# A change to a kernel

A Trainium2 kernel in raw Bass. Each change is traced through the code before it is run; then its result is given, and at the end why.

## The inputs

From the reference program:

~~~python
kernel_name = 'mk_seq_postln_d2_jaxref_r8_29ec37'
~~~

The reference program's inputs, by name, type and shape:

~~~text
L0_attn_resid_pre: float32 [8, 256, 128]
L0_attn_W_Q: float32 [16, 128, 64]
L0_attn_b_Q: float32 [16, 64]
L0_attn_W_K: float32 [16, 128, 64]
L0_attn_b_K: float32 [16, 64]
L0_attn_W_V: float32 [16, 128, 64]
L0_attn_b_V: float32 [16, 64]
L0_attn_W_O: float32 [16, 64, 128]
L0_attn_b_O: float32 [128]
L0_attn_ln1_w: float32 [128]
L0_attn_ln1_b: float32 [128]
L0_attn_ln2_w: float32 [128]
L0_attn_ln2_b: float32 [128]
L0_ffn_Wr: float32 [128, 16]
L0_ffn_br: float32 [16]
L0_ffn_W1: float32 [16, 128, 256]
L0_ffn_b1: float32 [16, 256]
L0_ffn_W2: float32 [16, 256, 128]
L0_ffn_b2: float32 [16, 128]
L1_attn_W1: float32 [1, 128]
L1_attn_b1: float32 [128]
L1_attn_W2: float32 [256, 128]
L1_ffn_wqkv: float32 [2, 128, 1536]
L1_ffn_q_scale: float32 [2, 64]
L1_ffn_k_scale: float32 [2, 64]
L1_ffn_wo: float32 [2, 512, 128]
L1_ffn_ln_g: float32 [2, 128]
L1_ffn_ln_b: float32 [2, 128]
L1_ffn_w1: float32 [2, 128, 682]
L1_ffn_b1: float32 [2, 682]
L1_ffn_w2: float32 [2, 341, 128]
L1_ffn_b2: float32 [2, 128]
~~~

## The kernel

This version passes the check below. Parts that the changes do not touch are left out, as marked.

~~~python
import concourse.bass as bass
from concourse import mybir
from contextlib import ExitStack
F32 = mybir.dt.float32
BF16 = mybir.dt.bfloat16
I32 = mybir.dt.int32
ALU = mybir.AluOpType
ACT = mybir.ActivationFunctionType
AX = mybir.AxisListType
P = 128
D = 128
B, S = 8, 256
TB = S // P
NT = B * TB
CH = 4
NC = NT // CH
EPS = 1e-5
H0, DH = 16, 64
PAIRS0 = H0 // 2
SLOTS = B * PAIRS0
WCOLS = 3 * P + 2
NE, HE = 16, 256
KE = HE // P
EROWS = NT * P
TILES = 2 * NT + NE - 1
XB = 6
UP_BANKS, DOWN_BANKS = (2, 3, 6), (4, 5, 7)
WROW = HE + KE
# ... lines 29 to 39 left out
def build_program(nc, A, out):
    with ExitStack() as ctx:
# ... lines 42 to 53 left out
        batch_rows = sb("batch_rows", [P, B])
# ... lines 55 to 62 left out
        steps = sb("steps", [P, TILES])
# ... lines 64 to 67 left out
        w_qkv0 = sb("w_qkv0", [P, PAIRS0, WCOLS])
        w_o0 = sb("w_o0", [P, PAIRS0, D])
# ... lines 70 to 111 left out
        xT = sb("xT", [P, NT * P])
# ... lines 113 to 121 left out
        qkv_in, wo_in, bias_in = sem("qkv_in"), sem("wo_in"), sem("bias_in")
        const_ready = sem("const_ready")
# ... lines 124 to 126 left out
        phase_done = sem("phase_done")
        def apart(eng):
            eng.wait_ge(const_ready, 1)
        def c_count(c, which):
            return min(2 * c + 3, 2 * NC) if which else max(2 * c, 1)
        def end_phase(eng, n):
            eng.drain().then_inc(phase_done, 1)
            eng.wait_ge(phase_done, 4 * n)
        rows_var, rows_rstd, a_xn, a_tr = (sem(n) for n in ("rows_var", "rows_rstd", "a_xn", "a_tr"))
        xn = x3
        bv_wide = acc[:, 0:PAIRS0, :]
        bv_ready = sem("bv_ready")
        bo_ready = sem("bo_ready")
        wst = [from_scratch(WCOLS) for i in range(4)]
        xst = [from_scratch(S) for i in range(4)]
# ... lines 142 to 146 left out
        xsum = from_scratch(B)
        vtot = from_scratch(PAIRS0 * (P + 2))
        outside = sb("outside", [P, SLOTS * 2])
        outsideT = sb("outsideT", [P, P])
        vout = sb("vout", [P, B, D])
# ... lines 152 to 157 left out
        zfill = sb("zfill", [P, NE * EROWS * D // (SLOTS * P)])
        d_fill = sem("d_fill")
        xd = nc.dram_tensor("routed_in", (NE * EROWS, D), F32, kind="Internal").ap()
        xd_fill = xd.rearrange("(g p r) d -> p g (r d)", g=SLOTS, p=P)
        staged = [sem(f"b_staged{i}") for i in range(4)]
        (b_zero, b_qk, b_qksb, b_v, b_vsb, b_s, b_nb, b_e, b_r, b_p, b_t0, b_t1, b_pt0, b_pt1, b_z, b_zsb) = (
# ... lines 164 to 169 left out
        def later(count):
            return not isinstance(count, int) or count > 0
        def run_slots(eng, slot):
# ... lines 173 to 175 left out
            with eng.Fori(0, (full[1] - full[0]) // 4) as i:
# ... lines 177 to 195 left out
        (c_x0, c_top, c_o, c_mid, c_u, c_var, c_rstd, c_x1, c_xtps, c_xt, c_lg, c_sub, c_exp, c_comb,
# ... lines 197 to 200 left out
        w1all = from_big(NE, WROW)
        w2all = from_big(NE, KE, D)
# ... lines 203 to 213 left out
        past = from_scratch(TILES, NE)
        tile_e = from_scratch(TILES)
        tile_c = from_scratch(TILES)
        tile_j = from_scratch(TILES)
# ... lines 218 to 222 left out
        tile_ei = sb("tile_ei", [1, TILES], I32)
        tile_row = sb("tile_row", [1, TILES], I32)
        xtile = [from_scratch(D) for i in range(XB)]
        xtT = [from_scratch(P) for i in range(3)]
        w1s = [from_scratch(WROW) for i in range(3)]
        gE = [from_scratch(KE, P) for i in range(3)]
        otile = [from_scratch(D) for i in range(4)]
        base = x0
        od = nc.dram_tensor("routed_out", (TILES * P, D), F32, kind="Internal").ap()
        x_tile = [sem(f"x_tile{i}") for i in range(XB)]
        o_tile = [sem(f"o_tile{i}") for i in range(4)]
        SELECTED, PLACED, MAPPED, RETURNS = 1, 2, 3, 4
        (d_w, d_b1, d_route, d_rank, d_sent, d_tr, d_xT, d_up, d_g, d_down, d_out) = (
            sem(f"d_{n}") for n in ("w", "b1", "route", "rank", "sent", "tr", "xT", "up", "g", "down", "out"))
# ... lines 237 to 255 left out
        def batch_live(b):
            return 0 <= b < B
        def run_batches(eng, batch):
            for b in range(-3, B):
# ... lines 260 to 270 left out
        hT = two(from_scratch, S)
# ... lines 272 to 286 left out
        hg = from_scratch(3, S)
        UNITS = LAYERS * B
        (f_xc, f_xT, f_hT, f_qk, f_sq, f_rot, f_add, f_ss, f_rk, f_kn, f_rq, f_rq8, f_vps, f_v, f_tr, f_trs,
         f_s, f_nb, f_e, f_p, f_r, f_pp, f_vm, f_t, f_pt0, f_pt1, f_z, f_zsb, f_wo, f_xm, f_sh, f_var, f_rstd, f_hn,
         f_h2ps, f_h2, f_g, f_a, f_gl, f_hg, f_w2, f_x, f_wqk, f_wv, f_wwo, f_wf1, f_wf2) = (
             sem(f"f_{n}") for n in (
                 "xc", "xT", "hT", "qk", "sq", "rot", "add", "ss", "rk", "kn", "rq", "rq8", "vps", "v", "tr",
                 "trs", "s", "nb", "e", "p", "r", "pp", "vm", "t", "pt0", "pt1", "z", "zsb", "wo", "xm", "sh", "var", "rstd",
                 "hn", "h2ps", "h2", "g", "a", "gl", "hg", "w2", "x", "wqk", "wv", "wwo", "wf1", "wf2"))
        layer_in = sem("layer_in")
        h_out = sem("h_out")
        def live(m):
            return not isinstance(m, int) or 0 <= m < UNITS
        def hidden_bank(half_, c):
            return bank(7)[0:FCH[c][1], c * S:(c + 1) * S] if c < 2 else bank(6)[0:FCH[c][1], half_ * S:(half_ + 1) * S]
        def layer1_load(load, la, parts):
            if "qk" in parts:
                load(wqkv1[:, 0:2 * INNER], A["L1_ffn_wqkv"][la, :, 0:2 * INNER])
            if "v" in parts:
                load(wqkv1[:, 2 * INNER:], A["L1_ffn_wqkv"][la, :, 2 * INNER:])
            if "o" in parts:
                load(wo1[:], A["L1_ffn_wo"][la].rearrange("(a p) d -> p a d", p=P))
            if "f1" in parts:
                load(wf1[:], A["L1_ffn_w1"][la])
            if "f2" in parts:
                load(wf2[:, 0:2, :], A["L1_ffn_w2"][la, 0:256, :].rearrange("(c p) d -> p c d", p=P))
                load(wf2[0:HID - 256, 2, :], A["L1_ffn_w2"][la, 256:HID, :])
                load(wf2[HID - 256:HID - 255, 2, :], A["L1_ffn_b2"][la:la + 1, :])
        def one(name):
            return A[name].rearrange("(a d) -> a d", a=1)
        def run_steps(eng, step, after=None):
            full = (2, UNITS - 4)
            for n in range(-3, full[0]):
                step(n, n % 2)
            with eng.Fori(0, (full[1] - full[0]) // 2) as i:
                for s in range(2):
                    step(i * 2 + (full[0] + s), s)
            for n in range(full[1], UNITS + 2):
                step(n, n % 2)
                if after:
                    after(n - full[1])
            if after:
                after(2 * NC - 2)
                after(2 * NC - 1)
        out_sem = sem("out_sem")
        N_ROWS = (6, 17)
        block = ctx.enter_context(nc.Block())
        @block.sync
        def _(sp_):
            sp_.dma_start(x0[:], A["L0_attn_resid_pre"].rearrange("b (t p) d -> p (b t) d", p=P)).then_inc(x_in, 16)
            sp_.wait_ge(rows_zero, 1)
            for r, src_ in ((R_LN1W, one("L0_attn_ln1_w")), (R_LN1B, one("L0_attn_ln1_b")), (R_CB1, one("L1_attn_b1"))):
                sp_.dma_start(vrows[0][r:r + 1, :], src_).then_inc(rows_in[0], 16)
            for r, name in ((R_BQ, "Q"), (R_BK, "K"), (R_BV, "V")):
                sp_.dma_start(vrows[0][r:r + PAIRS0, :], A[f"L0_attn_b_{name}"].rearrange("(a two) k -> a (two k)", two=2)
                              ).then_inc(rows_in[0], 16)
            for j, name in enumerate("QKV"):
                for h in range(2):
                    o = j * P + h * DH
                    sp_.dma_start(w_qkv0[:, :, o:o + DH],
                                  A[f"L0_attn_W_{name}"].rearrange("(a two) d k -> two d a k", two=2)[h]).then_inc(qkv_in, 16)
            sp_.dma_start(w_o0[:], A["L0_attn_W_O"].rearrange("h k d -> (h k) d").rearrange("(a p) d -> p a d", p=P)
                          ).then_inc(wo_in, 16)
            sp_.dma_start(bo_all[:], A["L0_attn_b_O"].partition_broadcast(P)).then_inc(bias_in, 16)
            sp_.dma_start(ln2b[:], A["L0_attn_ln2_b"].partition_broadcast(P)).then_inc(bias_in, 16)
            sp_.wait_ge(rows_zero, 2)
            def rows(r, n, src, w=P):
                sp_.dma_start(vrows[1][r:r + n, 0:w], src).then_inc(rows_in[1], 16)
            rows(R_B1, NE * KE, A["L0_ffn_b1"].rearrange("e (k p) -> (e k) p", p=P))
            for la in range(LAYERS):
                rows(R_LV + LV * la, 1, A["L1_ffn_ln_g"][la:la + 1, :])
                rows(R_LV + LV * la + 1, 1, A["L1_ffn_ln_b"][la:la + 1, :])
                for half in range(2):
                    for c, (o, w) in enumerate(FCH):
                        rows(R_LV + LV * la + 2 + 3 * half + c, 1,
                             A["L1_ffn_b1"][la:la + 1, half * HID + o:half * HID + o + w], w)
            def load(dst, src):
                sp_.dma_start(dst, src).then_inc(w_in, 16)
            load(ln2w[:], A["L0_attn_ln2_w"].partition_broadcast(P))
            load(w_r[:], A["L0_ffn_Wr"])
            load(br[:], A["L0_ffn_br"].partition_broadcast(P))
            load(b2e[:], A["L0_ffn_b2"])
            load(w1c[:], A["L1_attn_W1"].rearrange("a d -> (a d)").partition_broadcast(P))
            load(w2c[:], A["L1_attn_W2"].rearrange("(a p) d -> p a d", p=P))
            load(tab[:], A["tables"].rearrange("j (t p) k -> p j t k", p=P))
            for j, name in enumerate(("q", "k")):
# ... lines 373 to 415 stand in the diff
            n_in = [32]
            def second(dst, src_):
                sp_.dma_start(dst, src_).then_inc(layer_in, 16)
                n_in[0] += 16
            for ready in (f_wqk, f_wv, f_wwo, f_wf1, f_wf2):
                sp_.sem_inc(ready, B)
            sp_.wait_ge(f_rot, 4 * B)
            second(rotc[:], rot[:, 1])
            layer1_load(second, 1, ("qk",))
            sp_.wait_ge(layer_in, n_in[0])
            sp_.sem_inc(f_wqk, B)
            sp_.wait_ge(f_vps, 2 * B)
            layer1_load(second, 1, ("v",))
            sp_.wait_ge(layer_in, n_in[0])
            sp_.sem_inc(f_wv, B)
            sp_.wait_ge(f_wo, B)
            layer1_load(second, 1, ("o",))
            sp_.wait_ge(layer_in, n_in[0])
            sp_.sem_inc(f_wwo, B)
            sp_.wait_ge(f_hg, B)
            second(lv[:], vec[:, R_LV + LV:R_LV + 2 * LV])
            layer1_load(second, 1, ("f1",))
            sp_.wait_ge(layer_in, n_in[0])
            sp_.sem_inc(f_wf1, B)
            sp_.wait_ge(f_w2, B)
            layer1_load(second, 1, ("f2",))
            sp_.wait_ge(layer_in, n_in[0])
            sp_.sem_inc(f_wf2, B)
            outc = out.rearrange("b (t p) d -> p (b t) d", p=P)
            for c in range(NC):
                sp_.wait_ge(h_out, c + 1)
                sp_.dma_start(outc[:, c * CH:(c + 1) * CH, :], x5[:, c * CH:(c + 1) * CH, :]).then_inc(out_sem, 16)
            sp_.wait_ge(out_sem, 16 * NC)
        @block.gpsimd
        def _(pool):
            pool.memset(mhalf[:], -0.5)
            pool.memset(least[:], 1e-24)
            pool.memset(onecol[:], 1.0)
            pool.memset(ident[:], 0.0)
            pool.memset(causal[:], 1.0)
            pool.memset(band[:], 0.0)
            pool.memset(shift[:], 0.0)
            pool.memset(carry[:], 0.0)
            pool.memset(batch_rows[:], 1.0)
            pool.drain()
            pool.affine_select(out=ident[:], in_=ident[:], compare_op=ALU.not_equal, fill=1.0, base=0,
                               pattern=[[-1, P]], channel_multiplier=1)
            pool.affine_select(out=causal[:], in_=causal[:], compare_op=ALU.is_ge, fill=0.0, base=0,
                               pattern=[[-1, P]], channel_multiplier=1)
            pool.affine_select(out=band[:], in_=band[:], compare_op=ALU.is_ge, fill=NEG, base=0,
                               pattern=[[0, TB], [-1, P]], channel_multiplier=1)
            pool.affine_select(out=shift[:], in_=shift[:], compare_op=ALU.not_equal, fill=1.0, base=1,
                               pattern=[[-1, P]], channel_multiplier=1)
            pool.affine_select(out=carry[:], in_=carry[:], compare_op=ALU.not_equal, fill=1.0,
                               base=-(P - 1), pattern=[[-1, P]], channel_multiplier=1)
            pool.drain()
            pool.affine_select(out=band[:], in_=band[:], compare_op=ALU.is_ge, fill=NEG, base=WIN,
                               pattern=[[0, TB], [1, P]], channel_multiplier=-1)
            pool.drain()
            pool.memset(band[0:WIN, 1, WIN:P], 0.0)
            pool.drain()
            pool.affine_select(out=band[0:WIN, 1, WIN:P], in_=band[0:WIN, 1, WIN:P], compare_op=ALU.is_ge, fill=NEG,
                               base=0, pattern=[[1, WIN]], channel_multiplier=-1)
            pool.tensor_copy(identb[:], ident[:])
            pool.affine_select(out=batch_rows[:], in_=batch_rows[:], compare_op=ALU.is_ge, fill=0.0, base=0,
                               pattern=[[-H0, B]], channel_multiplier=1)
            pool.drain()
            pool.affine_select(out=batch_rows[:], in_=batch_rows[:], compare_op=ALU.is_ge, fill=0.0, base=H0 - 1,
                               pattern=[[H0, B]], channel_multiplier=-1)
            pool.memset(lower[:], 1.0)
            pool.memset(ones[:], 1.0)
            pool.memset(within[:], 1.0)
            pool.iota(ebase[:], [[EROWS, NE]], base=0, channel_multiplier=0, allow_small_or_imprecise_dtypes=True)
            pool.iota(steps[:], [[1, TILES]], base=0, channel_multiplier=0, allow_small_or_imprecise_dtypes=True)
            pool.drain()
            pool.memset(within[:, :, 0], 0.0)
            pool.affine_select(out=lower[:], in_=lower[:], compare_op=ALU.is_ge, fill=0.0, base=-1,
                               pattern=[[1, P]], channel_multiplier=-1)
            pool.drain().then_inc(const_ready, 1)
            for c in range(NC):
                pool.wait_ge(rows_var, c + 1)
                pool.tensor_tensor(rstd[:, c, :], ve[:, c, :], mhalf[:, 0:CH], ALU.pow).then_inc(rows_rstd, 1)
            end_phase(pool, 1)
            pool.wait_ge(bo_ready, 1)
            pool.wait_ge(bias_in, 32)
            def bias_add(c):
                y = x0[:, c * CH:(c + 1) * CH, :]
                pool.tensor_tensor(x3[:, c * CH:(c + 1) * CH, :], y, bo_all[:].unsqueeze(1).to_broadcast([P, CH, D]),
                                   ALU.add)
            def ln2_add(c):
                y = x0[:, c * CH:(c + 1) * CH, :]
                return pool.tensor_tensor(y, y, ln2b[:].unsqueeze(1).to_broadcast([P, CH, D]), ALU.add)
            def normalise(g, s, t):
                pool.wait_ge(b_r, g * 2 + t + 1)
                n = P if t == 0 else S
                y = pr[s][:, t, :, 0:n]
                pool.tensor_tensor(y, y, rs[s][:, t, :].unsqueeze(2).to_broadcast([P, 2, n]), ALU.mult).then_inc(b_p, 1)
            def outside_probs(g, s):
                pool.tensor_tensor(outside[:, bass.ds(g * 2, 2)], pr[s][:, 0, :, P], rs[s][:, 0, :], ALU.mult)
            def slot(g, r, q):
                s = r % 2
                if isinstance(g, int) and g in (-4, -3):
                    bias_add(2 * g + 8)
                    bias_add(2 * g + 9)
                    pool.drain()
                if slot_live(g + 2): normalise(g + 2, s, 0)
                if slot_live(g + 2): outside_probs(g + 2, s)
                if slot_live(g + 2): normalise(g + 2, s, 1)
                if isinstance(g, int) and g in (-1, 0, 1):
                    ln2_add(g + 1)
                if isinstance(g, int) and g == SLOTS - 1:
                    ln2_add(NC - 1)
                    pool.drain().then_inc(c_x0, 1)
            run_slots(pool, slot)
            end_phase(pool, 2)
            pool.memset(top2[:], -1.0)
            pool.drain().then_inc(c_top, 1)
            def ln_rstd(c, which):
                k = 2 * (c % 2) + which
                pool.tensor_tensor(rstd[:, k, :], ve[:, k, :], mhalf[:, 0:CH], ALU.pow).then_inc(c_rstd, 1)
            for q in range(NC + 1):
                if q < NC:
                    pool.wait_ge(c_mid, q + 1)
                    pool.tensor_tensor(uC[q % 2], mid[q % 2], x0[:, q * CH:(q + 1) * CH, :], ALU.add).then_inc(c_u, 1)
                    pool.wait_ge(c_var, c_count(q, 0))
                    ln_rstd(q, 0)
                if q >= 1:
                    pool.wait_ge(c_var, c_count(q - 1, 1))
                    ln_rstd(q - 1, 1)
            pool.wait_ge(d_route, PLACED)
            pool.wait_ge(d_fill, SLOTS * 16)
            for t in range(NT):
                for k in range(2):
                    pool.indirect_dma_start(out=xd, out_offset=bass.IndirectOffsetOnAxis(ap=sloti[:, k, t:t + 1], axis=0),
                                            in_=acc[:, t, :], in_offset=None).then_inc(d_sent, 16)
            pool.wait_ge(d_route, RETURNS)
            for i in range(4):
                pool.wait_ge(o_tile[i], 16 * len(range(i, TILES, 4)))
            def gather(b):
                for t in range(b * TB, (b + 1) * TB):
                    for k in range(2):
                        pool.indirect_dma_start(out=got[k][t], out_offset=None, in_=od,
                                                in_offset=bass.IndirectOffsetOnAxis(ap=backi[:, k, t:t + 1], axis=0)
# ... lines 559 to 564 stand in the diff
            def inverse_norm0(b):
                pool.wait_ge(e_mq, b + 1)
                pool.tensor_tensor(rn[b % 2][:], mq[b % 2][:], mhalf[:, 0:TB], ALU.pow).then_inc(e_rn, 1)
            def end_rstd(b):
                pool.wait_ge(e_yvar, b + 1)
                pool.tensor_tensor(rstd[:, 2 + b % 2, 0:TB], ve[:, 2 + b % 2, 0:TB], mhalf[:, 0:TB],
                                   ALU.pow).then_inc(e_yrstd, 1)
            def batch(b):
                if batch_live(b + 3): norm_rstd(b + 3)
                if batch_live(b): end_rstd(b)
                if batch_live(b + 3): inverse_norm0(b + 3)
# ... lines 576 to 586 stand in the diff
                if later(m):
                    pool.wait_ge(f_xT, m)
                apart(pool)
                pool.tensor_copy(xc[:], stream[:, bass.ds(m * TB, TB), :]).then_inc(f_xc, 1)
            def add_rot(m, s, i):
                j, t = 1 - i // 2, i % 2
                if later(m * 4 - 4):
                    pool.wait_ge(f_tr, m * 4 - 4)
                pool.wait_ge(f_rot, m * 4 + i + 1)
                pool.tensor_tensor(qk[s][t][:, j * INNER:(j + 1) * INNER], t1[i % 2], t2[i % 2],
                                   ALU.add).then_inc(f_add, 1)
            def inverse_norm(m, j):
                pool.wait_ge(f_ss, m * 2 + 2 - j)
                if j == 0 and later(m):
                    pool.wait_ge(f_rq8, m)
                o = rqk[:, :, j * H1:(j + 1) * H1]
                pool.tensor_tensor(o, ss[:, :, j * H1:(j + 1) * H1], half, ALU.pow).then_inc((f_rq, f_rk)[j], 1)
            def scale_keys(m, s):
                pool.drain()
                if live(m - 1):
                    values_there(m - 1)
                for t in range(TB):
                    kk = qk[s][t][:, INNER:].rearrange("p (h k) -> p h k", h=H1)
                    last = pool.tensor_tensor(kk, kk, rqk[:, t, H1:].unsqueeze(2).to_broadcast([P, H1, DH]), ALU.mult)
                last.then_inc(f_kn, 1)
            def ln_rstd(m):
                pool.wait_ge(f_var, m + 1)
                pool.tensor_tensor(rstd[:, 0, 0:TB], ve[:, 0, 0:TB], mhalf[:, 0:TB], ALU.pow).then_inc(f_rstd, 1)
            def normalise1(m, a):
                pool.wait_ge(f_r, m * 2 + a // 2 + 1)
                pool.tensor_tensor(p1[a % 2], p1[a % 2], rs1[a % 2].unsqueeze(3).to_broadcast([P, 2, TB, P]),
                                   ALU.mult).then_inc(f_pp, 1)
            def values_there(m):
                pool.wait_ge(f_v, m * 2 + 2)
                if later(m * 4 - 4):
                    pool.wait_ge(f_z, m * 4 - 4)
            def window_values(s):
                pool.tensor_copy(vmid[s][0:WIN, :], v1[s][0:WIN, 1, :])
                pool.drain()
                pool.tensor_copy(vmid[s][WIN:P, :], v1[s][WIN:P, 0, :])
                pool.drain().then_inc(f_vm, 1)
            def step(n, s):
                if live(n): normalise1(n, 1)
                if live(n - 1): ln_rstd(n - 1)
                if live(n + 2): add_rot(n + 2, s, 0)
                if live(n + 3): copy_x(n + 3)
                if live(n + 2): add_rot(n + 2, s, 1)
                if live(n + 2): inverse_norm(n + 2, 1)
                if live(n): normalise1(n, 3)
                if live(n + 2): scale_keys(n + 2, s)
                elif live(n + 1): values_there(n + 1)
                if live(n + 1): window_values(1 - s)
                if live(n + 2): add_rot(n + 2, s, 2)
                if live(n + 2): add_rot(n + 2, s, 3)
                if live(n + 2): inverse_norm(n + 2, 0)
            def end_rstd1(k):
                if k % 2 == 0:
                    return
                c = k // 2
                pool.wait_ge(rows_var, NC + c + 1)
                pool.tensor_tensor(rstd[:, 2 + c % 2, :], ve[:, 2 + c % 2, :], mhalf[:, 0:CH],
                                   ALU.pow).then_inc(rows_rstd, 1)
            run_steps(pool, step, end_rstd1)
        @block.scalar
        def _(act):
            act.wait_ge(vec_ps, 1)
            act.activation(vec[:, 0:R_B1], bank(7)[:, 0:R_B1], ACT.Copy)
            act.drain()
            act.activation(w_qkv0[:, :, 3 * P], vec[:, R_BQ:R_BQ + PAIRS0], ACT.Copy, scale=DH ** -0.5)
            act.activation(w_qkv0[:, :, 3 * P + 1], vec[:, R_BK:R_BK + PAIRS0], ACT.Copy)
            act.activation(bv_wide, vec[:, R_BV:R_BV + PAIRS0].unsqueeze(2).to_broadcast([P, PAIRS0, P]),
                           ACT.Copy).then_inc(bv_ready, 1)
            for c in range(NC):
                act.wait_ge(a_tr, c + 1)
                act.activation(xT[:, c * CH * P:(c + 1) * CH * P], bank(c), ACT.Identity,
                               scale=vec[:, R_LN1W:R_LN1W + 1], bias=vec[:, R_LN1B:R_LN1B + 1])
            end_phase(act, 1)
            def qk_out(g, r):
                s = r % 2
                act.wait_ge(b_qk, g + 1)
                if later(g - 1):
                    act.wait_ge(b_s, g - 1)
                act.activation(qT[s][:], bank(6)[:, 0:S], ACT.Identity, bias=wst[r][:, 3 * P:3 * P + 1],
                               scale=DH ** -0.5)
                act.activation(kT[s][:], bank(6)[:, S:2 * S], ACT.Identity,
                               bias=wst[r][:, 3 * P + 1:3 * P + 2]).then_inc(b_qksb, 1)
            def expo(g, s, t):
                act.wait_ge(b_nb, g + 1)
                if later(g - 1):
# ... lines 676 to 681 left out
            def probs_out(g):
                act.wait_ge(b_t0, g + 1)
                if later(g):
# ... lines 685 to 697 left out
            act.wait_ge(c_o, NC)
            act.activation(w1all[:, :, HE:WROW], vec[:, R_B1:R_B1 + NE * KE].rearrange("p (e k) -> p e k", k=KE),
                           ACT.Copy).then_inc(d_b1, 1)
            for c in range(NC):
                act.wait_ge(c_xtps, c + 1)
                act.activation(xT[:, c * CH * P:(c + 1) * CH * P], bank(4 + c % 2), ACT.Copy).then_inc(c_xt, 1)
# ... lines 704 to 710 left out
            for c in range(NC):
                comb_out(c)
            def gelu(j):
# ... lines 714 to 716 left out
                for kt in range(KE):
                    last = act.activation(gE[j % 3][:, kt, :], bank(UP_BANKS[j % 3])[:, kt * P:(kt + 1) * P], ACT.Gelu,
                                          bias=w1s[j % 3][:, HE + kt:HE + kt + 1])
                last.then_inc(d_g, 1)
            for j in range(TILES):
# ... lines 722 to 756 left out
            act.wait_ge(const_ready, 2)
            def shift_in(m, s):
                act.wait_ge(f_xT, m + 1)
                if later(m - 1):
                    act.wait_ge(f_vps, m * 2 - 2)
                act.activation(hT[s][0:64, :], bank(5)[0:64, 0:S], ACT.Copy)
                act.activation(hT[s][64:P, 1:S], bank(5)[64:P, 0:S - 1], ACT.Copy).then_inc(f_hT, 1)
            def square(m, i):
                act.wait_ge(f_qk, m * 4 + i + 1)
                if later(m * 4 + i - 1):
                    act.wait_ge(f_rot, m * 4 + i - 1)
                act.activation(sq1[i % 2], bank(4), ACT.Square).then_inc(f_sq, 1)
            def value_out(m, s, t):
                act.wait_ge(f_vps, m * 2 + t + 1)
                if later(m * 4 - 4):
                    act.wait_ge(f_z, m * 4 - 4)
                act.activation(v1[s][:, t, :], bank(4 + t), ACT.Copy).then_inc(f_v, 1)
            def turned_out(m, s, u):
                act.wait_ge(f_tr, m * 4 + u + 1)
                if later(m * 4 - 4):
# ... lines 777 to 783 left out
            def expo(m, s, a):
                act.wait_ge(f_nb, m * 4 + a + 1)
                if later(m * 4 + a - 1):
# ... lines 787 to 798 left out
            def z_out(m, s, a):
                act.wait_ge(f_z, m * 4 + a + 1)
                if later(m - 1):
# ... lines 802 to 808 left out
            def gelus(m):
                act.wait_ge(f_g, m + 1)
                if later(m):
# ... lines 812 to 841 left out
        def _(pe):
            pe.wait_ge(const_ready, 1)
            pe.wait_ge(rows_in[0], 16 * N_ROWS[0])
            pe.transpose(bank(7)[:, 0:P], vrows[0][:], ident[:]).then_inc(vec_ps, 1)
            for c in range(NC):
# ... lines 847 to 853 left out
            for a in range(PAIRS0):
                mm = pe.matmul(bank(5)[:, 0:D], bv_wide[:, a, :], w_o0[:, a, :],
                               start=(a == 0), stop=(a == PAIRS0 - 1))
            mm.then_inc(bo_ps, 1)
            pe.wait_ge(b_zero, 1)
            pe.wait_ge(qkv_in, 6 * 16)
            pe.wait_ge(outside_dve, XSUM)
            for a in range(PAIRS0):
                mm = pe.matmul(bank(4)[:, a * B:(a + 1) * B], w_qkv0[:, a, 2 * P:3 * P], xsum, start=True, stop=True)
            mm.then_inc(outside_pe, 1)
            def values_out():
                pe.wait_ge(outside_dve, VDIAG)
                for a in range(PAIRS0):
                    mm = pe.matmul(bank(5)[:, 0:D], vtot[:, a * P:(a + 1) * P], w_o0[:, a, :],
                                   start=(a == 0), stop=(a == PAIRS0 - 1))
                mm.then_inc(outside_pe, 1)
            def project(g, r, turn):
                pe.wait_ge(staged[r], (turn + 1) * 32)
                if later(g):
                    pe.wait_ge(b_qksb, g)
                for j in range(2):
                    mm = pe.matmul(bank(6)[:, j * S:(j + 1) * S], wst[r][:, j * P:(j + 1) * P], xst[r][:],
                                   start=True, stop=True)
                mm.then_inc(b_qk, 1)
            def project_v(g, r):
                if isinstance(g, int) and g == 0:
                    pe.wait_ge(outside_dve, VOUT)
                if later(g - 1):
                    pe.wait_ge(b_pt0, g - 1)
                    pe.wait_ge(b_pt1, g - 1)
                if later(g):
                    pe.wait_ge(b_vsb, g)
                for t in range(TB):
                    mm = pe.matmul(v_bank(t), xst[r][:, t * P:(t + 1) * P], wst[r][:, 2 * P:3 * P],
                                   start=True, stop=True, skip_group_check=True)
                mm.then_inc(b_v, 1)
            def scores(g, s):
                pe.wait_ge(b_qksb, g + 1)
                if later(g - 1):
# ... lines 893 to 907 left out
            def values(g, r):
                pe.wait_ge(b_pt0, g + 1)
                pe.wait_ge(b_pt1, g + 1)
                if later(g):
# ... lines 912 to 928 left out
            def attn_out0(c):
                if c >= 2:
                    pe.wait_ge(c_mid, c - 1)
                else:
                    pe.wait_ge(b_qksb, SLOTS)
                    pe.wait_ge(b_zsb, (CH // TB * PAIRS0, SLOTS)[c])
                for t in range(CH):
                    b, o = (c * CH + t) // TB, (t % TB) * P
                    for a in range(PAIRS0):
                        mm = pe.matmul(bank(6 + c % 2)[:, t * P:(t + 1) * P], zT[:, b * PAIRS0 + a, o:o + P],
                                       w_o0[:, a, :], start=(a == 0), stop=(t % TB == 1 and a == PAIRS0 - 1))
# ... lines 940 to 943 left out
                mm.then_inc(c_o, 1)
# ... lines 945 to 960 left out
            for c in range(2, NC):
                attn_out0(c)
            def logits(c):
                pe.wait_ge(c_xt, c + 1)
                for t in range(c * CH, (c + 1) * CH):
                    mm = pe.matmul(bank(2)[:, t * NE:(t + 1) * NE], xT[:, t * P:(t + 1) * P], w_r[:],
                                   start=True, stop=True)
                mm.then_inc(c_lg, 1)
            for c in range(NC):
# ... lines 970 to 972 left out
            logits(NC - 1)
# ... lines 974 to 988 left out
            pe.wait_ge(d_route, SELECTED)
# ... lines 990 to 993 left out
            for c in range(NC + 1):
                if c < NC:
# ... lines 996 to 998 left out
            def turn_tile(j):
                pe.wait_ge(x_tile[j % XB], 16 * (j // XB + 1))
                if j >= 2:
                    pe.wait_ge(d_xT, j - 1)
                pe.transpose(bank(j % 2)[:, 0:P], xtile[j % XB], ident[:]).then_inc(d_tr, 1)
            def up(j):
# ... lines 1005 to 1007 left out
                for kt in range(KE):
# ... lines 1009 to 1011 left out
            def down(j):
                pe.wait_ge(d_g, j + 1)
                if j >= 3:
                    pe.wait_ge(d_out, j - 2)
                for kt in range(KE):
                    mm = pe.matmul(bank(DOWN_BANKS[j % 3])[:, 0:D], gE[j % 3][:, kt, :],
                                   w2all[:, bass.ds(experts[j], 1), kt, :], start=(kt == 0), stop=(kt == KE - 1))
                mm.then_inc(d_down, 1)
            pe.wait_ge(d_route, MAPPED)
            experts = [pe.value_load(tile_ei[0:1, j:j + 1]) for j in range(TILES)]
            pe.wait_ge(d_w, 3 * 16)
            pe.wait_ge(c_acc, NC)
# ... lines 1024 to 1026 left out
            for j in range(TILES):
                if j + 2 < TILES:
                    turn_tile(j + 2)
                if j + 1 < TILES:
                    up(j + 1)
                down(j)
            pe.wait_ge(d_out, TILES)
# ... lines 1034 to 1073 left out
            pe.wait_ge(const_ready, 2)
            def turn_x(m):
                pe.wait_ge(f_xc, m + 1)
                if later(m):
                    pe.wait_ge(f_hT, m)
                if later(m - 1):
# ... lines 1080 to 1083 left out
            def project1(m, s, i):
# ... lines 1085 to 1087 left out
                if later(m * 4 + i):
                    pe.wait_ge(f_rot, m * 4 + i)
                if i == 1 and later(m):
                    pe.wait_ge(f_v, m * 2 - 1)
                j, t = 1 - i // 2, i % 2
                pe.matmul(bank(4), hT[s][:, t * P:(t + 1) * P], wqkv1[:, j * INNER:(j + 1) * INNER],
                          start=True, stop=True).then_inc(f_qk, 1)
            def project_v(m, s, t):
# ... lines 1096 to 1098 left out
                else:
                    if later(m):
# ... lines 1101 to 1103 left out
                pe.matmul(bank(4 + t), hT[s][:, t * P:(t + 1) * P], wqkv1[:, 2 * INNER:],
# ... lines 1105 to 1125 left out
            def scores1(m, s, a):
                if a % 2 == 0:
                    pe.wait_ge(f_trs, m * 4 + a + 2)
                if later(m * 4 + a):
# ... lines 1130 to 1148 left out
            def turn_probs1(m, a):
                pe.wait_ge((f_p, f_pp)[a % 2], m * 2 + a // 2 + 1)
                if later(m * 4 + a - 1):
# ... lines 1152 to 1168 left out
            def attn_out(m, s):
                pe.wait_ge(f_wwo, m + 1)
                pe.wait_ge(f_zsb, m * 4 + 4)
                if later(m):
# ... lines 1173 to 1190 left out
            def hidden(m, half_):
                if half_ == 1:
                    pe.wait_ge(f_wf1, m + 1)
                    pe.wait_ge(f_h2, m + 1)
                    pe.wait_ge(f_x, m + B)
# ... lines 1196 to 1201 left out
            def ffn_out(m):
                pe.wait_ge(f_wf2, m + 1)
                pe.wait_ge(f_hg, m + 1)
                for t in range(TB):
                    for c in range(3):
                        w = P if c < 2 else HID - 255
                        mm = pe.matmul(bank(7)[:, t * P:(t + 1) * P], hg[0:w, c, t * P:(t + 1) * P],
# ... lines 1209 to 1242 left out
        def _(dve):
# ... lines 1244 to 1259 left out
            for c in range(NC + 1):
                if c < NC:
# ... lines 1262 to 1267 left out
            dve.memset(zfill[:], 0.0)
            for s in range(2):
                dve.memset(scores_of(s)[:, :, P:S], 0.0)
            dve.drain().then_inc(b_zero, 1)
# ... lines 1272 to 1274 left out
            dve.tensor_reduce(xsum, xT[:].rearrange("p (b t n) -> p b t n", b=B, t=TB)[:, :, 1, :], AX.X, ALU.add
# ... lines 1276 to 1279 left out
            for h in range(2):
                rows = slice(h * DH, (h + 1) * DH)
                dve.tensor_copy(vtot[rows].rearrange("p (a n) -> p a n", n=P + 2)[:, :, h:h + P - 2:H0],
                                bank(4)[rows, 0:PAIRS0 * B].rearrange("p (a b) -> p a b", a=PAIRS0))
# ... lines 1284 to 1289 left out
            def inverse_sums(g, s, t):
                dve.wait_ge(b_e, g * 2 + t + 1)
                if later(g - 1):
                    dve.wait_ge(b_p, g * 2 - 2)
                dve.reciprocal(rs[s][:, t, :], sm[s][:, 2 * t:2 * t + 2]).then_inc(b_r, 1)
            def probs_out(g):
                dve.wait_ge(b_t1, g + 1)
                if later(g):
# ... lines 1298 to 1310 left out
            def v_out(g, r):
                dve.wait_ge(b_v, g + 1)
                if later(g - 3):
                    dve.wait_ge(b_z, g - 3)
                dve.tensor_copy(vS[r][:], psum[:, 4:6, 3 * P:4 * P]).then_inc(b_vsb, 1)
            def slot(g, r, q):
# ... lines 1317 to 1325 left out
                if isinstance(g, int) and g == -3:
                    dve.wait_ge(outside_pe, VPROJ)
                    dve.tensor_tensor(vout[:], bank(5)[:, 0:D].unsqueeze(1).to_broadcast([P, B, D]),
                                      batch_rows[:].unsqueeze(2).to_broadcast([P, B, D]), ALU.mult).then_inc(outside_dve, 1)
# ... lines 1330 to 1342 left out
            def mid_stats(c):
                dve.wait_ge(c_o, c + 1)
# ... lines 1345 to 1364 left out
            for c in range(NC):
                if c + 1 < NC:
# ... lines 1367 to 1370 left out
            post_apply(NC - 1)
            bc = lambda v: v.unsqueeze(2).to_broadcast([P, NT, NE])
            dve.wait_ge(c_top, 1)
            dve.wait_ge(c_lg, NC)
# ... lines 1375 to 1399 left out
            dve.drain().then_inc(d_route, 1)
# ... lines 1401 to 1424 left out
            dve.drain().then_inc(d_route, 1)
# ... lines 1426 to 1434 left out
            dve.tensor_scalar(tile_j[0:1, :], cum[0:1, NE - 1:NE].to_broadcast([1, TILES]), -1.0, None, ALU.add)
# ... lines 1436 to 1438 left out
            c1 = cum[0:1, :].unsqueeze(1).to_broadcast([1, TILES, NE])
            dve.tensor_tensor(past[0:1], c1, tile_j[0:1, :].unsqueeze(2).to_broadcast([1, TILES, NE]), ALU.is_le)
# ... lines 1441 to 1454 left out
            dve.tensor_copy(tile_row[:], tile_c[0:1, :])
            dve.drain().then_inc(d_route, 1)
# ... lines 1457 to 1470 left out
            dve.drain().then_inc(d_route, 1)
# ... lines 1472 to 1480 left out
            for c in range(NC):
# ... lines 1482 to 1485 left out
            dve.wait_ge(d_b1, 1)
            dve.wait_ge(d_w, 3 * 16)
            experts = [dve.value_load(tile_ei[0:1, j:j + 1]) for j in range(TILES)]
            def take_weights(j):
                if j >= 3:
                    dve.wait_ge(d_g, j - 2)
                dve.tensor_copy(w1s[j % 3], w1all[:, bass.ds(experts[j], 1), :].rearrange("p a n -> p (a n)"))
            def take_tile(j):
                dve.wait_ge(d_tr, j + 1)
# ... lines 1495 to 1497 left out
            def out_tile(j):
                dve.wait_ge(d_down, j + 1)
                if j >= 4:
                    dve.wait_ge(o_tile[j % 4], 16 * (j // 4))
                dve.tensor_copy(otile[j % 4], bank(DOWN_BANKS[j % 3])[:, 0:D]).then_inc(d_out, 1)
# ... lines 1503 to 1505 left out
            for j in range(1, TILES + 2):
                if j < TILES:
# ... lines 1508 to 1510 left out
                if j + 1 < TILES:
# ... lines 1512 to 1562 left out
            dve.wait_ge(const_ready, 2)
            dve.sem_inc(f_x, B)
            def rotate(m, i):
                j, t = 1 - i // 2, i % 2
                dve.wait_ge(f_sq, m * 4 + i + 1)
                if i % 2 == 0 and later(m):
# ... lines 1569 to 1571 left out
                if later(m * 4 + i - 1):
# ... lines 1573 to 1595 left out
            def normalise1(m, a):
                k = a % 2
                dve.wait_ge(f_e, m * 4 + a + 1)
                if a % 2:
                    if later(m * 2 + a // 2):
# ... lines 1601 to 1609 left out
            def residual_mid(m, s):
                dve.wait_ge(f_wo, m + 1)
                dve.tensor_tensor(xm[s][:], stream[:, bass.ds(m * TB, TB), :],
                                  bank(6)[:, 0:S].rearrange("p (t d) -> p t d", t=TB), ALU.add).then_inc(f_xm, 1)
            def residual_out(m, s):
                dve.wait_ge(f_w2, m + 1)
                dve.tensor_tensor(stream[:, bass.ds(m * TB + NT, TB), :], xm[s][:],
# ... lines 1617 to 1624 left out
            def gate(m):
                dve.wait_ge(f_a, m + 1)
                if later(m):
                    dve.wait_ge(f_w2, m)
                for c, (o, w) in enumerate(FCH):
                    last = dve.scalar_tensor_tensor(hg[0:w, c, :], hidden_bank(0, c), lv[0:w, 2 + c:3 + c],
# ... lines 1631 to 1653 left out
            def finish(k):
                c = k // 2
                x5c = x5[:, c * CH:(c + 1) * CH, :]
                if k % 2:
                    dve.wait_ge(rows_rstd, NC + c + 1)
# ... lines 1659 to 1666 left out
_INS = ['L0_attn_resid_pre', 'L0_attn_W_Q', 'L0_attn_b_Q', 'L0_attn_W_K', 'L0_attn_b_K', 'L0_attn_W_V',
        'L0_attn_b_V', 'L0_attn_W_O', 'L0_attn_b_O', 'L0_attn_ln1_w', 'L0_attn_ln1_b', 'L0_attn_ln2_w',
        'L0_attn_ln2_b', 'L0_ffn_Wr', 'L0_ffn_br', 'L0_ffn_W1', 'L0_ffn_b1', 'L0_ffn_W2', 'L0_ffn_b2',
# ... lines 1670 to 1685 left out
def kernel(**inputs):
# ... lines 1687 to 1690 left out
    arrays, A = {}, {}
    for name in _INS + ["tables"]:
        a = rotary_tables() if name == "tables" else np.ascontiguousarray(inputs[name])
        arrays[f"in_{name}"] = a
        A[name] = nc.dram_tensor(f"in_{name}", a.shape, mybir.dt.from_np(a.dtype), kind="ExternalInput").ap()
    out = nc.dram_tensor("out_0", (B, S, D), F32, kind="ExternalOutput").ap()
    build_program(nc, A, out)
    r = run_bass_kernel_spmd(nc, [arrays], core_ids=[0])
    return r.results[0]["out_0"]
~~~

## The check

Each version is built for the chip and then run in the instruction-level simulator with its race detector on. The run must end, and the outputs must be finite and agree with the reference within bounds. A version can fail by a data race, a semaphore race, a deadlock, NaN or inf, wrong values, a read of memory that it has not written, or a refusal by the build. The simulator fills memory that was never written with NaN and refuses most reads of bytes that still belong to an earlier tile.

## Change 1, to the kernel above

~~~diff
--- before.py
+++ after.py
@@ -373,43 +373,7 @@
                 load(qks[:, j], A[f"L1_ffn_{name}_scale"].rearrange("a b -> (a b)").partition_broadcast(P)
                      .rearrange("p (a b) -> p a b", a=LAYERS))
             layer1_load(load, 0, ("qk", "v", "o", "f1", "f2"))
-            sp_.wait_ge(phase_done, 4)
-            sp_.wait_ge(qkv_in, 6 * 16)
-            sp_.wait_ge(b_zero, 1)
-            def stage(b, a, g, s):
-                if later(g - 3):
-                    sp_.wait_ge(b_v, g - 3)
-                    sp_.wait_ge(b_qksb, g - 3)
-                sp_.dma_start(wst[s][:], w_qkv0[:, a, :]).then_inc(staged[s], 16)
-                sp_.dma_start(xst[s][:], xT[:, bass.ds(b * S, S)]).then_inc(staged[s], 16)
-                sp_.dma_start(xd_fill[:, bass.ds(g, 1), :].rearrange("p a n -> p (a n)"), zfill[:]).then_inc(d_fill, 16)
-            for a in range(PAIRS0):
-                stage(0, a, a, a % 4)
-            with sp_.Fori(1, B) as b:
-                with sp_.Fori(0, PAIRS0 // 4) as pp:
-                    for r in range(4):
-                        stage(b, pp * 4 + r, b * PAIRS0 + pp * 4 + r, r)
-            sp_.wait_ge(c_o, NC)
-            sp_.dma_start(w1all[:, :, 0:HE], A["L0_ffn_W1"].rearrange("e d h -> d e h")).then_inc(d_w, 16)
-            for k in range(KE):
-                sp_.dma_start(w2all[:, :, k, :], A["L0_ffn_W2"].rearrange("e (k p) d -> k p e d", p=P)[k]
-                              ).then_inc(d_w, 16)
-            sp_.wait_ge(d_route, MAPPED)
-            rows_of = [sp_.value_load(tile_row[0:1, j:j + 1]) for j in range(TILES)]
-            sp_.wait_ge(d_sent, 2 * NT * 16)
-            def fetch(j):
-                if j >= XB:
-                    sp_.wait_ge(d_tr, j - XB + 1)
-                sp_.dma_start(xtile[j % XB], xd[bass.ds(rows_of[j], P), :]).then_inc(x_tile[j % XB], 16)
-            def put(j):
-                sp_.wait_ge(d_out, j + 1)
-                sp_.dma_start(od[j * P:(j + 1) * P, :], otile[j % 4]).then_inc(o_tile[j % 4], 16)
-            for j in range(TILES + XB):
-                if j < TILES:
-                    fetch(j)
-                if j >= XB:
-                    put(j - XB)
-            sp_.wait_ge(phase_done, 12)
+            sp_.wait_ge(d_b1, 1)
             sp_.dma_start(lv[:], vec[:, R_LV:R_LV + LV]).then_inc(layer_in, 16)
             sp_.dma_start(rotc[:], rot[:, 0]).then_inc(layer_in, 16)
             sp_.wait_ge(layer_in, 32)
@@ -559,6 +523,11 @@
                                                 ).then_inc(got_in[b % 6], 16)
             gather(0)
             gather(1)
+            for s in range(2):
+                pool.memset(hT[s][64:P, 0:1], 0.0)
+                pool.drain()
+            pool.memset(hg[64:P, 2, :], 1.0)
+            pool.drain().then_inc(const_ready, 1)
             def norm_rstd(b):
                 pool.wait_ge(e_var, b + 1)
                 pool.tensor_tensor(rstd[:, b % 2, 0:TB], ve[:, b % 2, 0:TB], mhalf[:, 0:TB], ALU.pow).then_inc(e_rstd, 1)
@@ -576,11 +545,6 @@
                 if batch_live(b + 5): gather(b + 5)
             run_batches(pool, batch)
             end_phase(pool, 3)
-            for s in range(2):
-                pool.memset(hT[s][64:P, 0:1], 0.0)
-                pool.drain()
-            pool.memset(hg[64:P, 2, :], 1.0)
-            pool.drain().then_inc(const_ready, 1)
             half = mhalf[:].rearrange("p (t h) -> p t h", t=TB)
             def copy_x(m):
                 pool.wait_ge(f_x, m + 1)
~~~

### Trace

1. The diff, hunk by hunk.
 - Hunk 1 (sync queue): removes the waits on `phase_done` 4, `qkv_in` 96 and `b_zero`; all `stage(...)` calls (DMAs into `wst`, `xst`, `xd_fill`, with increments of `staged[0..3]` and `d_fill`); the wait on `c_o`; the loads of `w1all` and `w2all` (`d_w`); the wait on `d_route`, the `value_load`s of `tile_row`, the wait on `d_sent`; `fetch`/`put` (`x_tile`, `o_tile`); and the wait on `phase_done` 12. One line replaces them: `sp_.wait_ge(d_b1, 1)`.
 - Hunk 2 (pool queue): adds, after `gather(1)`, memsets of `hT[s][64:P, 0:1]` and `hg[64:P, 2, :]` and the drain that increments `const_ready`.
 - Hunk 3 (pool queue): removes the same lines from after `end_phase(pool, 3)`.

2. Does the removed block exist elsewhere on another queue? The diff has three hunks, and only hunk 1 touches these DMAs. The second hunk header, `@@ -559,6 +523,11 @@`, is offset by exactly 36 lines, which is the net removal of hunk 1 (43 lines to 7). So no insertion stands between hunk 1 and hunk 2. The third header, `-576,11 +545,6`, is offset by 31, which is -36 plus the 5 lines added. It removes 5, leaving a net -36, and no hunk follows. The scalar, tensor and vector blocks come later in the file and are unchanged.

3. Who else increments `staged`? The names are created in `staged = [sem(f"b_staged{i}") for i in range(4)]`. The only printed increments are in the removed `stage`: two DMAs of 16 each per slot, so 32 per turn. The consumer stands in the tensor block: `pe.wait_ge(staged[r], (turn + 1) * 32)` in `project`. For slot g=0, r=0, turn=0 the wait needs 32. With the block gone, `staged[0]` stays at 0.
 Could an omitted line increment it? The omitted lines belong to the version before the change, where `stage` already supplied exactly 32 per turn: 16 turns per ring slot, 64 slots over 4. A second producer would let the wait be met before the stage DMAs landed. The visible count matches the threshold on its own, so an additional producer is not indicated.

4. Does the tensor queue get as far as `project(0, ...)`? Before it stand `pe.wait_ge(b_zero, 1)`, `pe.wait_ge(qkv_in, 6 * 16)` and `pe.wait_ge(outside_dve, XSUM)`.
 `b_zero` comes from the vector queue's `dve.drain().then_inc(b_zero, 1)`, untouched. `qkv_in` comes from six sync DMAs, 3 names by 2 halves, each 16, making 96; they stand before the removed block. The XSUM increment is on the vector queue after its `tensor_reduce` of `xT`, whose writer is the scalar queue in phase 1. The scalar needs `vec_ps` and `a_tr`; none of these depends on the removed lines.
 Phase 1 ends with `phase_done` at 4, reached by the increments of `end_phase`; the printed callers include pool and act. The sync queue only waited on `phase_done` in the removed lines, so it was not one of the counted engines. Phase 1 therefore closes as before, and the tensor queue arrives at the first `project`.

5. What then stops? `project` with g=0 blocks on `staged[0] >= 32`. Its matmul would give `.then_inc(b_qk, 1)`; this never comes, so the scalar's `act.wait_ge(b_qk, g + 1)` in `qk_out` blocks. No `b_qksb` follows, so no `scores`. On the vector queue `dve.wait_ge(b_v, g + 1)` could not be met either, because `project_v` runs on the tensor queue behind the stuck wait. On the pool queue `normalise` waits at `pool.wait_ge(b_r, g * 2 + t + 1)`, which needs the vector's reciprocal after `b_e`, which needs the scalar's `expo`. All four compute queues stop in phase 2.

6. Does the sync queue's new wait release anything? `sp_.wait_ge(d_b1, 1)` needs the scalar's activation into `w1all[:, :, HE:WROW]`, which stands after `act.wait_ge(c_o, NC)`. `c_o` is incremented by `attn_out0` on the tensor queue, for which the first chunks wait on `b_qksb` 64 (`SLOTS`). The scalar is stuck in phase 2, so `d_b1` stays 0 and the sync queue stops as well. All five queues wait, with nothing in flight to wake them.

7. Could something else fail before that stop? The sync loads ahead of the removed block are unchanged. `sp_.dma_start(lv[:], vec[...])` and the rest now sit behind `d_b1`, which never fires, so their possible hazards (reading `vec` or `rot`, loading `lv` while phase 3 still runs) are never met. The pool's work before phase 2, `bias_add`, needs `bo_ready` and `bias_in` 32, both still supplied. The unwritten `wst` and `xst` would be read by `project`, but its semaphore wait precedes the matmul, so the unwritten bytes are not reached. The scalar's bias read of `wst[r]` lies behind `b_qk`. No NaN is consumed.

8. Had the queues gone on, would the later removals matter? `pool.wait_ge(d_fill, SLOTS * 16)` needs 1024 and gets 0; `pe.wait_ge(d_w, 3 * 16)` and `dve.wait_ge(d_w, 3 * 16)` need 48 and get 0; `pe.wait_ge(x_tile[j % XB], ...)` and the pool's `o_tile` waits lose every producer as well. Each is a further stop of the same kind.

9. What of the moved memsets? `hT` and `hg` come from `from_scratch`, as do `xtile`, `w1s`, `gE` and `otile`, so an overlay is conceivable; the offsets are in omitted lines. In program order they follow the pool's waits on `o_tile`, which are never met, so the question is not reached. `memset` on GpSimd to SBUF is legal, and the `const_ready` count still goes from 1 to 2 in source order.

10. Does the build object first? `xd` would be scattered into by the pool and no longer read by `fetch`; `rows_of` and `tile_row` merely lose a reader. `fetch`, `put` and `stage` are local to the sync function and are not referenced from another printed block. `n_in = [32]` still matches the two retained `layer_in` DMAs. No new operand appears beyond a wait on an existing semaphore. Nothing printed suggests a refusal; whether the builder checks for a wait without an increment is the same finding under the same heading of waiting for ever.

11. Weighing. The first fault met, on every schedule, is `pe.wait_ge(staged[r], (turn + 1) * 32)` at g=0 with no producer left. It precedes any read of unstaged data and any hazard of the moved memsets. The waits on `d_fill`, `d_w`, `x_tile` and `o_tile` would follow in the same way. The forecast is a hang in the attention phase of layer 0. Removing all the attention staging and the expert weight and tile traffic while keeping what consumes them could look like a cut-down probe, but the consumers remain whole and the new wait on `d_b1` and the moved memsets look like a real attempt to start the layer-1 loads earlier.

Verdict before the run: it deadlocks (chance of passing: 2 in 100).

### Result

The version deadlocked.

~~~text
DeadlockException: Deadlock detected!
simulate(): machine quiescent with 30 timeline(s) still parked — deadlock:
  core 0 I-1006: parked on SemWait { wait: SyncWait { sync_type: semaphore, id: 127, ant_name: Some("b_qk"), wait_mode: sem_ge_imm, wait_value: Some(1), wait_reg: None }, receive_overhead_ns: 8 }
  core 0 I-104: parked on SemWait { wait: SyncWait { sync_type: semaphore, id: 171, ant_name: Some("d_b1"), wait_mode: sem_ge_imm, wait_value: Some(1), wait_reg: None }, receive_overhead_ns: 0 }
  core 0 I-212: parked on SemWait { wait: SyncWait { sync_type: semaphore, id: 134, ant_name: Some("b_r"), wait_mode: sem_ge_imm, wait_value: Some(1), wait_reg: None }, receive_overhead_ns: 35 }
[cut]
~~~

## Trying a fix

Steps 5 and 6 found it: `b_qk` parked at 1 is `qk_out`, starved by `project` behind `staged[0]`; `d_b1` parked at 1 is the sync queue's new wait. The message is cut. The removed producers must return before that wait, which then replaces only `phase_done` 12.

~~~diff
--- before.py
+++ after.py
@@ -374,4 +374,40 @@
                      .rearrange("p (a b) -> p a b", a=LAYERS))
             layer1_load(load, 0, ("qk", "v", "o", "f1", "f2"))
+            sp_.wait_ge(phase_done, 4)
+            sp_.wait_ge(qkv_in, 6 * 16)
+            sp_.wait_ge(b_zero, 1)
+            def stage(b, a, g, s):
+                if later(g - 3):
+                    sp_.wait_ge(b_v, g - 3)
+                    sp_.wait_ge(b_qksb, g - 3)
+                sp_.dma_start(wst[s][:], w_qkv0[:, a, :]).then_inc(staged[s], 16)
+                sp_.dma_start(xst[s][:], xT[:, bass.ds(b * S, S)]).then_inc(staged[s], 16)
+                sp_.dma_start(xd_fill[:, bass.ds(g, 1), :].rearrange("p a n -> p (a n)"), zfill[:]).then_inc(d_fill, 16)
+            for a in range(PAIRS0):
+                stage(0, a, a, a % 4)
+            with sp_.Fori(1, B) as b:
+                with sp_.Fori(0, PAIRS0 // 4) as pp:
+                    for r in range(4):
+                        stage(b, pp * 4 + r, b * PAIRS0 + pp * 4 + r, r)
+            sp_.wait_ge(c_o, NC)
+            sp_.dma_start(w1all[:, :, 0:HE], A["L0_ffn_W1"].rearrange("e d h -> d e h")).then_inc(d_w, 16)
+            for k in range(KE):
+                sp_.dma_start(w2all[:, :, k, :], A["L0_ffn_W2"].rearrange("e (k p) d -> k p e d", p=P)[k]
+                              ).then_inc(d_w, 16)
+            sp_.wait_ge(d_route, MAPPED)
+            rows_of = [sp_.value_load(tile_row[0:1, j:j + 1]) for j in range(TILES)]
+            sp_.wait_ge(d_sent, 2 * NT * 16)
+            def fetch(j):
+                if j >= XB:
+                    sp_.wait_ge(d_tr, j - XB + 1)
+                sp_.dma_start(xtile[j % XB], xd[bass.ds(rows_of[j], P), :]).then_inc(x_tile[j % XB], 16)
+            def put(j):
+                sp_.wait_ge(d_out, j + 1)
+                sp_.dma_start(od[j * P:(j + 1) * P, :], otile[j % 4]).then_inc(o_tile[j % 4], 16)
+            for j in range(TILES + XB):
+                if j < TILES:
+                    fetch(j)
+                if j >= XB:
+                    put(j - XB)
             sp_.wait_ge(d_b1, 1)
             sp_.dma_start(lv[:], vec[:, R_LV:R_LV + LV]).then_inc(layer_in, 16)
~~~

All removed increments return with their former counts: 32 per `staged` turn, 1024 on `d_fill`, 48 on `d_w`, and those of `x_tile` and `o_tile`. The early `lv` and `rotc` loads and the moved memsets now really run beside the batches of phase 3. The put loop and the `o_tile` waits order them after the expert tiles, but a left-out overlay with the batch buffers could still race or spoil the moved constants. That is the main risk. Chance of passing: 66 in 100.

The patched version passed the check.

The run confirms that the restored increments end the deadlock; the patched version was not run on a chip. It cures the fault, and the moved memsets and the missing `phase_done` 12 wait stay. It gives up starting the `lv` and `rotc` loads before the put loop. There the `d_b1` wait adds no order: `put` already waits for `d_out`, raised behind `dve.wait_ge(d_b1, 1)`. An earlier place, after the `w2all` loads, is untested.

## Why change 1 failed

A wait for at least a count passes only if increments reaching that count remain in the program. Before the change the two DMAs of `stage` supplied exactly the 32 that each turn of `project` needs, and data and count came together.

A chip would hang too: by the Trainium skill's page "Debugging Trainium Hangs", an unsatisfiable set of semaphore waits is a usual cause of a kernel-level hang.

The trace in hindsight. Steps 3 to 6 decided it. The recounts hold: 2 × 16 = 32 per turn, 64 / 4 = 16 turns, 64 × 16 = 1024 for `d_fill`, 3 × 16 = 48 for `d_w`, offsets 36 and 31. These details are false and change nothing in the verdict: step 7 puts `bias_add` before phase 2, though it is called after `end_phase(pool, 1)`, and step 10 says that `rows_of` loses a reader, though the diff deletes `rows_of` itself. Step 3 inferred that omitted lines hold no other producer; the parked `b_qk` agrees with that. Step 9 left the overlay of `hT` and `hg` open; the patched version keeps the moved memsets, and the simulator found no race there. That they and the `lv` and `rotc` loads touch no bytes still in use in phase 3 rests on left-out lines; the pass is the only evidence for it. The extra stops of step 8 are absent from the patched version, since the same hunk restores those producers.

To carry over. When a change deletes a block of DMAs from one queue, list each semaphore the block increments and look on every queue for waits that remain; a threshold that the remaining increments cannot reach stops its queue there, and with it all that depends on that queue.
